# A change to a kernel

A Trainium2 kernel in raw Bass. Each change is traced through the code before it is run; then its result is given, and at the end why.

## The inputs

From the reference program:

~~~python
kernel_name = 'mk_seq_preln_d1_jaxref_r4_e9fa6a'
~~~

The reference program's inputs, by name, type and shape:

~~~text
L0_attn_x: float32 [2, 2048, 256]
L0_attn_Wq: float32 [256, 256]
L0_attn_bq: float32 [256]
L0_attn_Wk: float32 [256, 256]
L0_attn_bk: float32 [256]
L0_attn_Wv: float32 [256, 256]
L0_attn_bv: float32 [256]
L0_attn_Wo: float32 [256, 256]
L0_attn_bo: float32 [256]
L0_ffn_rW1: float32 [256, 512]
L0_ffn_rb1: float32 [512]
L0_ffn_rW2: float32 [512, 4]
L0_ffn_rb2: float32 [4]
L0_ffn_We1: float32 [4, 256, 1024]
L0_ffn_be1: float32 [4, 1024]
L0_ffn_We2: float32 [4, 1024, 256]
L0_ffn_be2: float32 [4, 256]
~~~

## The kernel

This version passes the check below. Parts that the changes do not touch are left out, as marked.

~~~python
from contextlib import ExitStack
import numpy as np
import concourse.bass as bass
from concourse import mybir
F32 = mybir.dt.float32
F32R = mybir.dt.float32r
BF16 = mybir.dt.bfloat16
ALU = mybir.AluOpType
ACT = mybir.ActivationFunctionType
AXIS = mybir.AxisListType
P = 128
BATCH, SEQ, DIM = 2, 2048, 256
HEADS = 16
HD = DIM // HEADS
TOKENS = BATCH * SEQ
TILES = TOKENS // P
BT = 4
BLOCK = BT * P
BLOCKS = TOKENS // BLOCK
BPS = SEQ // BLOCK
ST = SEQ // P
KD = DIM // P
NHEADS = BATCH * HEADS
EXPERTS, HIDDEN, RHID = 4, 1024, 512
MH = HIDDEN // P
MR = RHID // P
JUMP, LOCAL_STRENGTH, WINDOW, EPS = 0.6, 0.4, 3, 1e-10
LN_EPS = 1e-5
PIECES = 3
PIECE_RUNS = (3, 2, 1)
STACK = HD * sum(PIECE_RUNS)
SROWS = STACK + PIECES
WIN = P + 2 * WINDOW
BAND = BT * WIN + 2 * WINDOW
LOOK = 20
SHIFT_AT = 13
QUAD = 32
GATE_STEPS = 13
def ds(start, size):
    return bass.ds(start, size)
def twice(engine, pairs, body):
    with engine.Fori(0, pairs - 1) as i:
        body(i, False)
    body(pairs - 1, True)
# ... lines 45 to 51 left out
def project(nc, ctx, dram, keep):
    def sb(name, shape, dt=F32):
        return ctx.enter_context(nc.sbuf_tensor(name, shape, dt))
    def sem(name):
        return ctx.enter_context(nc.semaphore(name))
    x_sb, v_sb, ident = keep["x"], keep["v"], keep["ident"]
# ... lines 58 to 70 left out
    psum = ctx.enter_context(nc.psum_tensor("psum_project", [P, 8, BLOCK], F32))
# ... lines 72 to 74 left out
    const_in, const_set = sem("const_in"), sem("const_set")
# ... lines 76 to 91 left out
    pairs = BLOCKS // 2
    CONSTS = 9
    block = ctx.enter_context(nc.Block())
    @block.sync
    def _(sp):
        for dst, src in (
            (ident[:], dram["ident"]), (keep["jump"][:], dram["jump"]),
            (w["q"][:], dram["wqT"].rearrange("(k p) n -> p k n", p=P)),
            (w["k"][:], dram["wkT"].rearrange("(k p) n -> p k n", p=P)),
            (w["v"][:], dram["wvT"].rearrange("(k p) n -> p k n", p=P)),
            (bias_qk[:, 0, :], dram["bq"]),
            (bias_qk[:, 1, :], dram["bk"]),
            (bias_v[:], dram["bv"].rearrange("(o f) -> o f", o=1).partition_broadcast(P)),
            (bias_o[:], dram["bo"].rearrange("(o f) -> o f", o=1).partition_broadcast(P)),
        ):
            sp.dma_start(dst, src).then_inc(const_in, 16)
        with sp.Fori(0, pairs) as i:
            for u in range(2):
                t = (2 * i + u) * BT
                sp.wait_ge(x_in[u], 16 * i)
                sp.dma_start(x_sb[:, ds(t, BT), :],
                             dram["x"].rearrange("(n p) f -> p n f", p=P)[:, ds(t, BT), :]).then_inc(x_in[u], 16)
        with sp.Fori(0, pairs) as i:
            for u in range(2):
                blk = 2 * i + u
                for qk in range(2):
                    for m in range(KD):
                        sp.wait_ge(piece3[m], 2 * blk + qk + 1)
                        head = (blk // BPS) * HEADS + m * (HEADS // KD)
                        for c in range(PIECES):
                            dst = dram["qk_pieces"][qk, ds(head, HEADS // KD), c, :, ds((blk % BPS) * BLOCK, BLOCK)]
                            sp.dma_start(dst, pieces[u][:, qk, c, m, :]).then_inc(stored[u], 16)
        for u in range(2):
            sp.wait_ge(stored[u], 16 * 2 * KD * PIECES * pairs)
    @block.gpsimd
    def _(pool):
        nc.gpsimd.memset(half[:], -0.5).then_inc(const_set, 1)
        nc.gpsimd.memset(v_sb[:, :, 0, :], 0.0).then_inc(const_set, 1)
        nc.gpsimd.memset(v_sb[:, :, ST + 1, :], 0.0).then_inc(const_set, 1)
        pool.wait_ge(const_set, 3)
        def rstds(i, last):
            for u in range(2):
                pool.wait_ge(var_ready[u], i + 1)
                nc.gpsimd.tensor_tensor(rstd[u][:], var[u][:], half[:], ALU.pow).then_inc(rstd_ready[u], 1)
        with pool.Fori(0, pairs) as i:
            rstds(i, False)
        pool.wait_ge(const_in, 16 * CONSTS)
        for u in range(2):
            pool.wait_ge(xn_ready[u], pairs)
        nc.gpsimd.tensor_tensor(x_sb[:], x_sb[:], bias_o[:].unsqueeze(1).broadcast_to([P, TILES, DIM]),
                                ALU.add).then_inc(const_set, 1)
    @block.vector
    def _(dve):
        STEPS = 2
# ... lines 146 to 194 left out
        def body(i, last):
            norm(i, 1)
            normalise(i, 1)
            evacuate(i, 0)
            if not last:
                norm(i + 1, 0)
                normalise(i + 1, 0)
            evacuate(i, 1)
        twice(dve, pairs, body)
    @block.scalar
    def _(act):
        act.wait_ge(const_in, 16 * CONSTS)
        def copy_T(i, u):
            act.wait_ge(t_ready[u], i + 1)
            nc.scalar.activation(xnT[u][:], ps_t[u], ACT.Copy).then_inc(xnT_ready[u], 1)
        def first_pieces(i, u):
            blk = 2 * i + u
            act.wait_ge(stored[u], 16 * 2 * KD * PIECES * i)
            for qk in range(2):
                for m in range(KD):
                    act.wait_ge(qk_ready[m], 2 * blk + qk + 1)
                    nc.scalar.activation(pieces[u][:, qk, 0, m, :], ps_qk[m], ACT.Identity,
                                         bias=bias_qk[:, qk, m:m + 1]).then_inc(piece1[m], 1)
        copy_T(0, 0)
        def body(i, last):
            copy_T(i, 1)
            first_pieces(i, 0)
            if not last:
                copy_T(i + 1, 0)
            first_pieces(i, 1)
        twice(act, pairs, body)
    @block.tensor
    def _(pe):
        pe.wait_ge(const_in, 16 * CONSTS)
        def transposes(i, u):
            pe.wait_ge(xn_ready[u], i + 1)
            pe.wait_ge(xnT_ready[u], i)
            for k in range(KD):
                for t in range(BT):
                    last = nc.tensor.transpose(ps_t[u][:, k, t * P:(t + 1) * P],
                                               xn[u][:, t, k * P:(k + 1) * P], ident[:])
            last.then_inc(t_ready[u], 1)
        def products(i, u):
            blk = 2 * i + u
            pe.wait_ge(xnT_ready[u], i + 1)
            for vb in range(2):
                pe.wait_ge(v_read[vb], blk)
                for t in range(2):
                    for k in range(KD):
                        last = nc.tensor.matmul(ps_v[vb][:, t * DIM:(t + 1) * DIM],
                                                xnT[u][:, k, (2 * vb + t) * P:(2 * vb + t + 1) * P],
                                                w["v"][:, k, :], start=k == 0, stop=k == KD - 1)
                last.then_inc(v_ready[vb], 1)
            for qk in range(2):
                for m in range(KD):
                    pe.wait_ge(qk_read[m], 2 * blk + qk)
                    for k in range(KD):
                        last = nc.tensor.matmul(ps_qk[m], w["qk"[qk]][:, k, m * P:(m + 1) * P], xnT[u][:, k, :],
                                                start=k == 0, stop=k == KD - 1)
                    last.then_inc(qk_ready[m], 1)
        transposes(0, 0)
        def body(i, last):
            transposes(i, 1)
            products(i, 0)
            if not last:
                transposes(i + 1, 0)
            products(i, 1)
        twice(pe, pairs, body)
def attend(nc, ctx, dram, keep):
    def sb(name, shape, dt=F32):
        return ctx.enter_context(nc.sbuf_tensor(name, shape, dt))
    def sem(name):
        return ctx.enter_context(nc.semaphore(name))
# ... lines 268 to 282 left out
    psum = ctx.enter_context(nc.psum_tensor("psum_attend", [P, 8, BLOCK], F32))
# ... lines 284 to 288 left out
    CH = BPS
# ... lines 290 to 303 left out
    pairs = NHEADS // 2
    LOADS = 2 * len(PIECE_RUNS)
    PV_OPEN = 2
    POOL_SET = 6
    block = ctx.enter_context(nc.Block())
    @block.sync
    def _(sp):
        def load(q_stack, k_stack, n, signal):
            row = 0
            for j, run in enumerate(PIECE_RUNS):
                span = slice(row, row + run * HD)
                sp.dma_start(q_stack[span, :], dram["qk_pieces"][0, ds(n, 1), 0:run, :, :].squeeze(0)
                             ).then_inc(signal, 16)
                sp.dma_start(k_stack[span, :], dram["qk_pieces"][1, ds(n, 1), j:j + 1, :, :].squeeze(0)
                             .broadcast_to([run, HD, SEQ])).then_inc(signal, 16)
                row += run * HD
        def load_shift(m, u):
            sp.wait_ge(shift_copied, m + 1)
            for c in range(PIECES):
                sp.dma_start(score_q[u][STACK + c:STACK + c + 1, :].rearrange("o (t q) -> o t q", q=P),
                             shift_row[c * ST:(c + 1) * ST, :]).then_inc(shift_in[u], 16)
        load(max_q[0], max_k[0], 0, max_in[0])
        load(score_q[0], score_k[0], 0, score_in[0])
        load(max_q[1], max_k[1], 1, max_in[1])
        load(score_q[1], score_k[1], 1, score_in[1])
        load_shift(0, 0)
        def body(i, last):
            for u in range(2):
                n = 2 * i + u
                if not last:
                    sp.wait_ge(m_ready, 2 * ST * (n + 1))
                    load(max_q[u], max_k[u], n + 2, max_in[u])
                if not (last and u):
                    load_shift(n + 1, 1 - u)
                if not last:
                    sp.wait_ge(s_ready, CH * ST * (n + 1))
                    load(score_q[u], score_k[u], n + 2, score_in[u])
        twice(sp, pairs, body)
    @block.gpsimd
    def _(pool):
        for u in range(2):
            nc.gpsimd.memset(v_ones[u][:], 1.0).then_inc(ones_set, 1)
            pool.wait_ge(ones_set, 2 * u + 1)
            nc.gpsimd.memset(score_k[u][STACK:SROWS, :], 1.0).then_inc(ones_set, 1)
            pool.wait_ge(ones_set, 2 * u + 2)
        nc.gpsimd.tensor_copy(ident16[:], ident[:]).then_inc(ones_set, 1)
        pool.wait_ge(ones_set, 5)
        nc.gpsimd.memset(heads_sb[:], 1.0).then_inc(o_copied, 1)
        pool.wait_ge(o_copied, 1)
        def stage(n, u):
            nc.gpsimd.tensor_copy(v_ones[u][:, :, 0:HD], v_sb[:, ds(n, 1), 1:ST + 1, :].squeeze(1)
                                  ).then_inc(v_in, 1)
        stage(0, 0)
        pool.wait_ge(v_in, 1)
        stage(1, 1)
        with pool.Fori(0, pairs - 1) as i:
            for u in range(2):
                n = 2 * i + u
                pool.wait_ge(pv_done, ST * (n + 1) + PV_OPEN)
                pool.wait_ge(v_in, n + 2)
                stage(n + 2, u)
# ... lines 365 to 402 left out
        def body(i, last):
            for u in range(2):
                n = 2 * i + u
                for kb in range(ST):
                    ahead = kb + LOOK - ST
                    if not (last and u + ahead // ST > 0):
                        maxima(ST * (n + 1) + ahead, ahead % ST)
                    if kb == 1:
                        normalise(n)
                    if ahead == ST - 1 and not (last and u):
                        split_shift(n + 1)
# ... lines 414 to 416 left out
    def _(act):
        act.sem_inc(pv_done, PV_OPEN)
        act.sem_inc(tok_used, 1)
        def exp(n, kb, c):
            j = CH * kb + c
            act.wait_ge(s_ready, CH * ST * n + j + 1)
            if c == 0:
                act.wait_ge(pv_done, ST * n + kb - 1 + PV_OPEN)
            nc.scalar.activation(probs[kb % 2][:, c * BLOCK:(c + 1) * BLOCK], ps_s[j % 3], ACT.Exp,
                                 scale=float(HD) ** -0.5).then_inc(exp_done, 1)
        def copy_shift(m):
            act.wait_ge(shift_tr, m + 1)
            nc.scalar.activation(shift_row[:], ps_shift, ACT.Copy).then_inc(shift_copied, 1)
        def copy_tok(n):
            act.wait_ge(tok_used, n + 1)
            act.wait_ge(o_tr, n + 1)
            nc.scalar.activation(heads_tok[:], ps_tr, ACT.Copy).then_inc(tok_copied, 1)
        copy_shift(0)
        for c in range(CH):
            exp(0, 0, c)
        def body(i, last):
            for u in range(2):
                n = 2 * i + u
                for kb in range(1, ST):
                    exp(n, kb, 0)
                    if kb == 1:
                        copy_tok(n)
                    if kb == SHIFT_AT + 1 and not (last and u):
                        act.wait_ge(shift_in[u], 16 * PIECES * (i + 1))
                        copy_shift(n + 1)
                    for c in range(1, CH):
                        exp(n, kb, c)
                if not (last and u):
                    for c in range(CH):
                        exp(n + 1, 0, c)
                act.wait_ge(o_tr, n + 1)
                act.wait_ge(pv_done, ST * (n + 1) + PV_OPEN)
                nc.scalar.activation(heads_sb[:], ps_o, ACT.Copy).then_inc(o_copied, 1)
        twice(act, pairs, body)
        copy_tok(NHEADS)
    @block.tensor
    def _(pe):
# ... lines 459 to 484 left out
        def transpose_shift(m):
            wait_apart(pe, count, shift_ready, m + 1, ones_set, POOL_SET - 1)
            nc.tensor.transpose(ps_shift, shift[:].rearrange("p c t -> p (c t)"), ident16[:]).then_inc(shift_tr, 1)
        def transpose_heads(n):
            pe.wait_ge(o_copied, n + 1)
# ... lines 490 to 507 left out
        for c in range(CH):
            scores(0, 0, 0, c)
        def body(i, last):
            for u in range(2):
                n = 2 * i + u
                pe.wait_ge(v_in, n + 1)
                for kb in range(ST):
                    ahead = kb + LOOK - ST
                    g, mu = ST * (n + 1) + ahead, (u + 1 + ahead // ST) % 2
                    more_maxima = not (last and u + ahead // ST > 0)
                    more_scores = not (last and u == 1 and kb == ST - 1)
                    nxt = (n, kb + 1, u) if kb < ST - 1 else (n + 1, 0, 1 - u)
                    if ahead == ST and more_maxima:
                        pe.wait_ge(max_in[mu], 16 * LOADS * (i + 2))
                    if kb == ST - 1 and more_scores:
                        pe.wait_ge(score_in[1 - u], 16 * LOADS * (i + 1 + u))
                        pe.wait_ge(shift_in[1 - u], 16 * PIECES * (i + 1 + u))
                    if more_scores:
                        scores(*nxt, 0)
                    if more_maxima:
                        maxima(g, ahead % ST, mu, 0)
                    if kb == 0:
                        pe.wait_ge(m_read, 2 * g if more_maxima else 2 * ST * NHEADS)
                        transpose_heads(n)
                    if kb == SHIFT_AT and not (last and u):
                        pe.wait_ge(m_read, 2 * g if more_maxima else 2 * ST * NHEADS)
                        transpose_shift(n + 1)
                    if more_scores:
                        for c in range(1, CH):
                            scores(*nxt, c)
                    if more_maxima:
                        if kb == 0:
                            pe.wait_ge(tok_copied, n + 1)
                        if kb == SHIFT_AT:
                            pe.wait_ge(shift_copied, n + 2)
                        maxima(g, ahead % ST, mu, 1)
                    values(n, kb, u)
# ... lines 545 to 547 left out
def route(nc, ctx, dram, keep):
    def sb(name, shape, dt=F32):
        return ctx.enter_context(nc.sbuf_tensor(name, shape, dt))
    def sem(name):
        return ctx.enter_context(nc.semaphore(name))
    x_sb, v_sb, o_sb, ident, jump = (keep[n] for n in ("x", "v", "o", "ident", "jump"))
# ... lines 554 to 573 left out
    psum = ctx.enter_context(nc.psum_tensor("psum_route", [P, 8, BLOCK], F32))
# ... lines 575 to 578 left out
    const_in, half_set = sem("route_const_in"), sem("half_set")
    w_hi, w_lo = sem("w_r1_hi_set"), sem("w_r1_lo_set")
# ... lines 581 to 585 left out
    xn_ready, t_ready, hi_ready, lo_ready = (sem(n) for n in ("route_xn", "route_t", "hi_ready", "lo_ready"))
# ... lines 587 to 589 left out
    CONSTS = 4
# ... lines 591 to 598 left out
    def _(sp):
        for dst, src in ((w_r1, dram["rW1"].rearrange("(k p) n -> p k n", p=P)),
                         (w_o[:], dram["woT"].rearrange("(k p) n -> p k n", p=P)),
                         (w_r2[:], dram["rW2"].rearrange("(k p) n -> p k n", p=P)),
                         (b_r1[:], dram["rb1"])):
            sp.dma_start(dst, src).then_inc(const_in, 16)
        with sp.Fori(0, BLOCKS) as i:
            sp.wait_ge(a_ready[KD - 1], i)
            sp.dma_start(band[:], dram["band"][ds(i % BPS, 1)].squeeze(0)).then_inc(band_in, 16)
    @block.gpsimd
    def _(pool):
        nc.gpsimd.memset(half[:], -0.5).then_inc(half_set, 1)
        pool.wait_ge(half_set, 1)
        with pool.Fori(0, BLOCKS) as i:
            pool.wait_ge(var_ready, i + 1)
            nc.gpsimd.tensor_tensor(rstd[:], var[:], half[:], ALU.pow).then_inc(rstd_ready, 1)
    @block.scalar
    def _(act):
        def stage(i):
            heads, kt = (i // BPS) * HEADS, (i % BPS) * BT
            act.wait_ge(a_ready[KD - 1], i)
            def tiles(src, at, n):
                return src[:, ds(heads, HEADS), ds(at, n), :].rearrange("p h t d -> p t h d")
            def to(dst):
                return dst[:].rearrange("p t (h d) -> p t h d", d=HD)
            nc.scalar.activation(to(o_st), tiles(o_sb[:, 1:NHEADS + 1], kt, BT), ACT.Copy)
            nc.scalar.activation(to(v_st), tiles(v_sb, kt + 1, BT), ACT.Copy)
            for p0, p1, at in ((0, 64, kt + BT + 1), (64, 96, kt + BT + 1), (96, P, kt)):
                last = nc.scalar.activation(v_halo[p0:p1, :].rearrange("p (h d) -> p h d", d=HD),
                                            v_sb[p0:p1, ds(heads, HEADS), ds(at, 1), :].squeeze(2), ACT.Copy)
            last.then_inc(staged, 1)
        def first(i):
            for m in range(KD):
                act.wait_ge(a_ready[m], i + 1)
                if m == 0:
                    act.wait_ge(o_ready, i)
                nc.scalar.activation(attnT[:, m, :], ps_a[m], ACT.Copy).then_inc(a_copied[m], 1)
        def second(i):
            act.wait_ge(t_ready, i + 1)
            nc.scalar.activation(xT_hi[:, :, ds(i * BLOCK, BLOCK)], ps_t, ACT.Copy).then_inc(hi_ready, 1)
            for m in range(MR):
                act.wait_ge(r_ready[m], i + 1)
                nc.scalar.activation(rh[:, m, :], ps_r[m % 2], ACT.Gelu, bias=b_r1[:, m:m + 1]
                                     ).then_inc(rh_ready[m], 1)
            act.wait_ge(lg_ready, i + 1)
            nc.scalar.activation(logitsT[:], ps_r[0], ACT.Copy).then_inc(lg_copied, 1)
        act.wait_ge(const_in, 16 * CONSTS)
        nc.scalar.activation(w_r1_hi[:], w_r1, ACT.Copy).then_inc(w_hi, 1)
        act.wait_ge(w_lo, 1)
        stage(0)
        first(0)
        with act.Fori(0, BLOCKS - 1) as i:
            stage(i + 1)
            first(i + 1)
            second(i)
        second(BLOCKS - 1)
    @block.vector
    def _(dve):
        count = dve.alloc_register("route_count")
        dve.wait_ge(w_hi, 1)
        nc.vector.tensor_tensor(w_r1_lo[:], w_r1, w_r1_hi[:].bitcast(F32), ALU.subtract).then_inc(w_lo, 1)
        def first(i):
            tiles = ds(i * BT, BT)
            dve.wait_ge(o_ready, i + 1)
            nc.vector.tensor_tensor(x_sb[:, tiles, :].rearrange("p t f -> p (t f)"),
                                    ps_w.rearrange("p b f -> p (b f)"),
                                    x_sb[:, tiles, :].rearrange("p t f -> p (t f)"), ALU.add).then_inc(residual, 1)
            wait_apart(dve, count, residual, i + 1, w_lo, 1)
            for t in range(BT):
                last = nc.vector.bn_stats(stats[:, t, :], x_sb[:, ds(i * BT + t, 1), :].squeeze(1))
            last.then_inc(stat_step, 1)
            wait_apart(dve, count, stat_step, 2 * i + 1, w_lo, 1)
            for t in range(BT):
                last = nc.vector.bn_aggr(mv[:, t, :], stats[:, t, :])
            last.then_inc(stat_step, 1)
            dve.wait_ge(stat_step, 2 * i + 2)
            nc.vector.tensor_scalar_add(var[:], mv[:, :, 1], LN_EPS).then_inc(var_ready, 1)
            dve.wait_ge(rstd_ready, i + 1)
            dve.wait_ge(t_ready, i)
            for t in range(BT):
                last = nc.vector.tensor_scalar(xn[:, t, :], x_sb[:, ds(i * BT + t, 1), :].squeeze(1),
                                               mv[:, t, 0:1], rstd[:, t:t + 1], ALU.subtract, ALU.mult)
            last.then_inc(xn_ready, 1)
        def second(i):
            cols = ds(i * BLOCK, BLOCK)
            dve.wait_ge(hi_ready, i + 1)
            nc.vector.tensor_tensor(xT_lo[:, :, cols], ps_t, xT_hi[:, :, cols].bitcast(F32), ALU.subtract
                                    ).then_inc(lo_ready, 1)
            dve.wait_ge(lg_tr, i + 1)
            nc.vector.tensor_reduce(logits[:, ds(i * BT, BT), :],
                                    ps_r[1].rearrange("p (c j e) -> p c e j", c=BT, j=MR)[:, :, 0:EXPERTS, :],
                                    axis=AXIS.X, op=ALU.add).then_inc(lg_read, 1)
        first(0)
        with dve.Fori(0, BLOCKS - 1) as i:
            first(i + 1)
            second(i)
        second(BLOCKS - 1)
    @block.tensor
    def _(pe):
        pe.wait_ge(const_in, 16 * CONSTS)
        pe.wait_ge(w_lo, 1)
        def first(i):
            pe.wait_ge(band_in, 16 * (i + 1))
# ... lines 702 to 726 left out
        def second(i):
            pe.wait_ge(xn_ready, i + 1)
            pe.wait_ge(lo_ready, i)
            for k in range(KD):
                for t in range(BT):
                    last = nc.tensor.transpose(ps_t[:, k, t * P:(t + 1) * P], xn[:, t, k * P:(k + 1) * P], ident[:])
            last.then_inc(t_ready, 1)
            pe.wait_ge(lo_ready, i + 1)
            cols = ds(i * BLOCK, BLOCK)
            for m in range(MR):
# ... lines 737 to 760 left out
def experts(nc, ctx, dram, keep):
    def sb(name, shape, dt=F32):
        return ctx.enter_context(nc.sbuf_tensor(name, shape, dt))
    def sem(name):
        return ctx.enter_context(nc.semaphore(name))
    x_sb, xT_hi, xT_lo, logits = (keep[n] for n in ("x", "xT_hi", "xT_lo", "logits"))
    raw1 = sb("raw1", [P, KD, HIDDEN])
    raw2 = sb("raw2", [P, MH, DIM])
    w1 = [(sb(f"w1_hi{u}", [P, KD, HIDDEN], F32R), sb(f"w1_lo{u}", [P, KD, HIDDEN], F32R)) for u in range(2)]
    w2 = [(sb(f"w2_hi{u}", [P, MH, DIM], F32R), sb(f"w2_lo{u}", [P, MH, DIM], F32R)) for u in range(2)]
    b1 = sb("b1", [P, EXPERTS, MH])
    b2 = sb("b2", [P, EXPERTS, DIM])
    b_r2 = sb("b_r2", [P, EXPERTS])
    before = sb("before", [P, 2, EXPERTS, EXPERTS])
    h = [sb(f"h{c}", [P, BLOCK]) for c in range(2)]
    h_hi = [sb(f"h_hi{c}", [P, BLOCK], F32R) for c in range(4)]
    h_lo = [sb(f"h_lo{c}", [P, BLOCK], F32R) for c in range(4)]
    NT = [P, TILES]
    top = sb("top", NT)
    prob = sb("prob", [P, TILES, EXPERTS])
    cmp = [sb(f"cmp{c}", [P, TILES, EXPERTS, EXPERTS]) for c in range(1)]
    cmp.append(h[0][:].rearrange("p (t e j) -> p t e j", e=EXPERTS, j=EXPERTS))
    rank = sb("rank", [P, TILES, EXPERTS])
    gate = sb("gate", [P, TILES, EXPERTS])
    psum = ctx.enter_context(nc.psum_tensor("psum_experts", [P, 8, BLOCK], F32))
    ps_h = [psum[:, c, :] for c in range(2)]
    ps_y = [psum[:, 2 + t, 0:DIM] for t in range(BT)]
    const_in = sem("expert_const_in")
    raw_in, hi_set, lo_set = sem("raw_in"), sem("weights_hi"), sem("weights_lo")
    gate_step, shifted, exp_ready = sem("gate_step"), sem("shifted"), sem("exp_ready")
    h_ready = [sem(f"h_ready{c}") for c in range(2)]
    gelu_done = [sem(f"gelu_done{c}") for c in range(2)]
    h_hi_ready = sem("h_hi_ready")
    h_lo_ready = [sem(f"h_lo_ready{c}") for c in range(2)]
    h_used = [sem(f"h_used{c}") for c in range(4)]
    y_ready = [sem(f"y_ready{t}") for t in range(BT - 1)]
    y_read = [sem(f"y_read{t}") for t in range(BT)]
    acc_done, out_stored = sem("acc_done"), sem("out_stored")
    CONSTS = 4
    block = ctx.enter_context(nc.Block())
    @block.sync
    def _(sp):
        for e in range(EXPERTS):
            sp.wait_ge(lo_set, 2 * e)
            sp.dma_start(raw1[:], dram["We1"][e].rearrange("(k p) n -> p k n", p=P)).then_inc(raw_in, 16)
            sp.dma_start(raw2[:], dram["We2"][e].rearrange("(k p) n -> p k n", p=P)).then_inc(raw_in, 16)
            if e == 0:
                for dst, src in ((b1[:], dram["be1"]), (b2[:], dram["be2"].rearrange("(o e) f -> o e f", o=1)
                                                        .partition_broadcast(P)),
                                 (b_r2[:], dram["rb2"].rearrange("(o e) -> o e", o=1).partition_broadcast(P)),
                                 (before[:], dram["before"].rearrange("(o c) e j -> o c e j", o=1)
                                  .partition_broadcast(P))):
                    sp.dma_start(dst, src).then_inc(const_in, 16)
        with sp.Fori(0, BLOCKS) as i:
            sp.wait_ge(acc_done, (EXPERTS - 1) * BLOCKS + i + 1)
            sp.dma_start(dram["out"].rearrange("(n p) f -> p n f", p=P)[:, ds(i * BT, BT), :],
                         x_sb[:, ds(i * BT, BT), :]).then_inc(out_stored, 16)
        sp.wait_ge(out_stored, 16 * BLOCKS)
    @block.gpsimd
    def _(pool):
        for e in range(1, EXPERTS):
            pool.wait_ge(raw_in, 32 * (e + 1))
            if e >= 2:
                pool.wait_ge(h_used[3], 2 * BLOCKS * (e - 1))
            for n, (raw, w) in enumerate(((raw1, w1), (raw2, w2))):
                nc.gpsimd.tensor_copy(w[e % 2][0][:], raw[:]).then_inc(hi_set, 1)
                pool.wait_ge(hi_set, 2 * e + n + 1)
                nc.gpsimd.tensor_tensor(w[e % 2][1][:], raw[:], w[e % 2][0][:].bitcast(F32), ALU.subtract
                                        ).then_inc(lo_set, 1)
                pool.wait_ge(lo_set, 2 * e + n + 1)
    @block.scalar
    def _(act):
        act.wait_ge(shifted, 1)
        nc.scalar.activation(prob[:], prob[:], ACT.Exp).then_inc(exp_ready, 1)
        act.wait_ge(raw_in, 32)
        for n, (raw, w) in enumerate(((raw1, w1), (raw2, w2))):
            nc.scalar.activation(w[0][0][:], raw[:], ACT.Copy).then_inc(hi_set, 1)
        act.wait_ge(const_in, 16 * CONSTS)
        act.wait_ge(gate_step, GATE_STEPS)
        for e in range(EXPERTS):
            with act.Fori(0, BLOCKS) as b:
                n = e * BLOCKS + b
                for m in range(MH):
                    act.wait_ge(h_ready[m % 2], MH // 2 * n + m // 2 + 1)
                    act.wait_ge(h_lo_ready[m % 2], MH // 2 * n + m // 2)
                    nc.scalar.activation(h[m % 2][:], ps_h[m % 2], ACT.Gelu, bias=b1[:, e, m:m + 1]
                                         ).then_inc(gelu_done[m % 2], 1)
    @block.vector
    def _(dve):
        done = [0]
        def gate_op(instruction):
            instruction.then_inc(gate_step, 1)
            done[0] += 1
            dve.wait_ge(gate_step, done[0])
        per_tile = [P, TILES, EXPERTS]
        pairs = [P, TILES, EXPERTS, EXPERTS]
        dve.wait_ge(const_in, 16 * CONSTS)
        gate_op(nc.vector.tensor_tensor(logits[:], logits[:], b_r2[:].unsqueeze(1).broadcast_to(per_tile), ALU.add))
        gate_op(nc.vector.tensor_reduce(top[:], logits[:], axis=AXIS.X, op=ALU.max))
        nc.vector.tensor_tensor(prob[:], logits[:], top[:].unsqueeze(2).broadcast_to(per_tile), ALU.subtract
                                ).then_inc(shifted, 1)
        dve.wait_ge(exp_ready, 1)
        gate_op(nc.vector.tensor_reduce(top[:], prob[:], axis=AXIS.X, op=ALU.add))
        gate_op(nc.vector.reciprocal(top[:], top[:]))
        gate_op(nc.vector.tensor_tensor(prob[:], prob[:], top[:].unsqueeze(2).broadcast_to(per_tile), ALU.mult))
        p_j, p_e = prob[:].unsqueeze(2).broadcast_to(pairs), prob[:].unsqueeze(3).broadcast_to(pairs)
        for c, op in enumerate((ALU.is_gt, ALU.is_ge)):
            scratch = cmp[c] if c else cmp[c][:]
            gate_op(nc.vector.tensor_tensor(scratch, p_j, p_e, op))
            gate_op(nc.vector.tensor_tensor(scratch, scratch, before[:, c].unsqueeze(1).broadcast_to(pairs),
                                            ALU.mult))
        gate_op(nc.vector.tensor_tensor(cmp[1], cmp[1], cmp[0][:], ALU.add))
        gate_op(nc.vector.tensor_reduce(rank[:], cmp[1], axis=AXIS.X, op=ALU.add))
        gate_op(nc.vector.tensor_scalar(rank[:], rank[:], 1.5, None, ALU.is_lt))
        gate_op(nc.vector.tensor_tensor(gate[:], prob[:], rank[:], ALU.mult))
        assert done[0] == GATE_STEPS
        for n, (raw, w) in enumerate(((raw1, w1), (raw2, w2))):
            dve.wait_ge(hi_set, n + 1)
            nc.vector.tensor_tensor(w[0][1][:], raw[:], w[0][0][:].bitcast(F32), ALU.subtract).then_inc(lo_set, 1)
        def halves(n, m):
            s = MH * n + m
            dve.wait_ge(gelu_done[m % 2], MH // 2 * n + m // 2 + 1)
            dve.wait_ge(h_used[m % 4], MH // 4 * n + m // 4)
            nc.vector.tensor_copy(h_hi[m % 4][:], h[m % 2][:]).then_inc(h_hi_ready, 1)
            dve.wait_ge(h_hi_ready, s + 1)
            nc.vector.tensor_tensor(h_lo[m % 4][:], h[m % 2][:], h_hi[m % 4][:].bitcast(F32), ALU.subtract
                                    ).then_inc(h_lo_ready[m % 2], 1)
        def accumulate(e, b):
            n = e * BLOCKS + b
            dve.wait_ge(acc_done, n)
            for t in range(BT):
                acc, g = x_sb[:, ds(b * BT + t, 1), :].squeeze(1), gate[:, ds(b * BT + t, 1), e]
                if t < BT - 1:
                    dve.wait_ge(y_ready[t], n + 1)
                else:
                    dve.wait_ge(h_used[3], 2 * (n + 1))
                nc.vector.scalar_tensor_tensor(acc, ps_y[t], g, acc, ALU.mult, ALU.add).then_inc(y_read[t], 1)
            for t in range(BT):
                acc, g = x_sb[:, ds(b * BT + t, 1), :].squeeze(1), gate[:, ds(b * BT + t, 1), e]
                dve.wait_ge(y_read[t], n + 1)
                last = nc.vector.scalar_tensor_tensor(acc, b2[:, e, :], g, acc, ALU.mult, ALU.add)
            last.then_inc(acc_done, 1)
        halves(0, 0)
        for e in range(EXPERTS):
            def body(b, last):
                n = e * BLOCKS + b
                for m in range(1, MH):
                    halves(n, m)
                if not (last and e == EXPERTS - 1):
                    halves(n + 1, 0)
                accumulate(e, b)
            twice(dve, BLOCKS, body)
    @block.tensor
    def _(pe):
        def hidden(e, b, m):
            n = e * BLOCKS + b
            pe.wait_ge(gelu_done[m % 2], MH // 2 * n + m // 2)
            feats, cols = slice(m * P, (m + 1) * P), ds(b * BLOCK, BLOCK)
            hi, lo = w1[e % 2]
            terms = [(w, xs, k) for w, xs in ((hi, xT_hi), (hi, xT_lo), (lo, xT_hi)) for k in range(KD)]
            for j, (w, xs, k) in enumerate(terms):
                last = nc.tensor.matmul(ps_h[m % 2], w[:, k, feats], xs[:, k, cols],
                                        start=j == 0, stop=j == len(terms) - 1)
            last.then_inc(h_ready[m % 2], 1)
        def output(e, b, m):
            n = e * BLOCKS + b
            hi, lo = w2[e % 2]
            pe.wait_ge(h_lo_ready[m % 2], MH // 2 * n + m // 2 + 1)
            for t in range(BT):
                toks = slice(t * P, (t + 1) * P)
                if m == 0:
                    pe.wait_ge(y_read[t], n)
                terms = ((h_hi, hi), (h_hi, lo), (h_lo, hi))
                for j, (hs, w) in enumerate(terms):
                    last = nc.tensor.matmul(ps_y[t], hs[m % 4][:, toks], w[:, m, :],
                                            start=m == 0 and j == 0, stop=m == MH - 1 and j == 2)
                if t == BT - 1:
                    last.then_inc(h_used[m % 4], 1)
                elif m == MH - 1:
                    last.then_inc(y_ready[t], 1)
        pe.wait_ge(lo_set, 1)
        hidden(0, 0, 0)
        pe.wait_ge(lo_set, 2)
        for e in range(EXPERTS):
            def body(b, last):
                for m in range(MH):
                    if m < MH - 1:
                        hidden(e, b, m + 1)
                    elif not last:
                        hidden(e, b + 1, 0)
                    elif e < EXPERTS - 1:
                        pe.wait_ge(lo_set, 2 * (e + 2))
                        hidden(e + 1, 0, 0)
                    output(e, b, m)
            twice(pe, BLOCKS, body)
def program(nc, dram):
    with ExitStack() as whole:
        def sb(name, shape, dt=F32):
            return whole.enter_context(nc.sbuf_tensor(name, shape, dt))
# ... lines 960 to 963 left out
        dram["qk_pieces"] = nc.dram_tensor("qk_pieces", (2, NHEADS, PIECES, HD, SEQ), BF16, kind="Internal").ap()
        with ExitStack() as tokens:
            keep["v"] = tokens.enter_context(nc.sbuf_tensor("v_sb", [P, NHEADS, ST + 2, HD], F32))
            keep["o"] = tokens.enter_context(nc.sbuf_tensor("o_sb", [P, NHEADS + 1, ST, HD], F32))
# ... lines 968 to 970 left out
            for n in ("xT_hi", "xT_lo"):
                keep[n] = whole.enter_context(nc.sbuf_tensor(n, [P, KD, TOKENS], F32R, side="right"))
# ... lines 973 to 994 left out
def kernel(**inputs):
# ... lines 996 to 1016 left out
    dram = {n: nc.dram_tensor(f"in_{n}", v.shape, mybir.dt.from_np(v.dtype), kind="ExternalInput").ap()
            for n, v in arrays.items()}
    dram["out"] = nc.dram_tensor("out", (TOKENS, DIM), F32, kind="ExternalOutput").ap()
# ... lines 1020 to 1023 left out
~~~

## The check

Each version is built for the chip and then run in the instruction-level simulator with its race detector on. The run must end, and the outputs must be finite and agree with the reference within bounds. A version can fail by a data race, a semaphore race, a deadlock, NaN or inf, wrong values, a read of memory that it has not written, or a refusal by the build. The simulator fills memory that was never written with NaN and refuses most reads of bytes that still belong to an earlier tile.

## Change 1, to the kernel above

~~~diff
--- before.py
+++ after.py
@@ -763,6 +763,7 @@
         return ctx.enter_context(nc.sbuf_tensor(name, shape, dt))
     def sem(name):
         return ctx.enter_context(nc.semaphore(name))
+    LAG, PS_H, H, HALVES, Y = 2, 4, 2, 4, 2
     x_sb, xT_hi, xT_lo, logits = (keep[n] for n in ("x", "xT_hi", "xT_lo", "logits"))
     raw1 = sb("raw1", [P, KD, HIDDEN])
     raw2 = sb("raw2", [P, MH, DIM])
@@ -772,79 +773,99 @@
     b2 = sb("b2", [P, EXPERTS, DIM])
     b_r2 = sb("b_r2", [P, EXPERTS])
     before = sb("before", [P, 2, EXPERTS, EXPERTS])
-    h = [sb(f"h{c}", [P, BLOCK]) for c in range(2)]
-    h_hi = [sb(f"h_hi{c}", [P, BLOCK], F32R) for c in range(4)]
-    h_lo = [sb(f"h_lo{c}", [P, BLOCK], F32R) for c in range(4)]
-    NT = [P, TILES]
-    top = sb("top", NT)
+    h = [sb(f"h{c}", [P, BLOCK]) for c in range(H)]
+    h_hi = [sb(f"h_hi{c}", [P, BLOCK], F32R) for c in range(HALVES)]
+    h_lo = [sb(f"h_lo{c}", [P, BLOCK], F32R) for c in range(HALVES)]
+    top = sb("top", [P, TILES])
     prob = sb("prob", [P, TILES, EXPERTS])
-    cmp = [sb(f"cmp{c}", [P, TILES, EXPERTS, EXPERTS]) for c in range(1)]
-    cmp.append(h[0][:].rearrange("p (t e j) -> p t e j", e=EXPERTS, j=EXPERTS))
+    beaten = sb("beaten", [P, TILES, EXPERTS, EXPERTS])
+    level = h[H - 1][:].rearrange("p (t e j) -> p t e j", e=EXPERTS, j=EXPERTS)
     rank = sb("rank", [P, TILES, EXPERTS])
     gate = sb("gate", [P, TILES, EXPERTS])
     psum = ctx.enter_context(nc.psum_tensor("psum_experts", [P, 8, BLOCK], F32))
-    ps_h = [psum[:, c, :] for c in range(2)]
-    ps_y = [psum[:, 2 + t, 0:DIM] for t in range(BT)]
+    ps_h = [psum[:, c, :] for c in range(PS_H)]
+    ps_y = [[psum[:, PS_H + 2 * u + t // 2, (t % 2) * DIM:(t % 2 + 1) * DIM] for t in range(BT)] for u in range(Y)]
+    CUT1, CUT2 = 4, 2
+    cols = [slice(c * HIDDEN // CUT1, (c + 1) * HIDDEN // CUT1) for c in range(CUT1)]
+    rows = [slice(c * MH // CUT2, (c + 1) * MH // CUT2) for c in range(CUT2)]
+    parts = ([(raw1[:, :, s], w1[0][0][:, :, s], w1[0][1][:, :, s]) for s in cols] +
+             [(raw2[:, s, :], w2[0][0][:, s, :], w2[0][1][:, s, :]) for s in rows])
     const_in = sem("expert_const_in")
+    logits_in = sem("logits_consts_in")
+    part_in = [sem(f"part_in{c}") for c in range(CUT1 + CUT2)]
+    part_hi, part_lo = sem("part_hi"), sem("part_lo")
     raw_in, hi_set, lo_set = sem("raw_in"), sem("weights_hi"), sem("weights_lo")
     gate_step, shifted, exp_ready = sem("gate_step"), sem("shifted"), sem("exp_ready")
-    h_ready = [sem(f"h_ready{c}") for c in range(2)]
-    gelu_done = [sem(f"gelu_done{c}") for c in range(2)]
-    h_hi_ready = sem("h_hi_ready")
-    h_lo_ready = [sem(f"h_lo_ready{c}") for c in range(2)]
-    h_used = [sem(f"h_used{c}") for c in range(4)]
-    y_ready = [sem(f"y_ready{t}") for t in range(BT - 1)]
-    y_read = [sem(f"y_read{t}") for t in range(BT)]
+    h_ready = sem("h_ready")
+    gelu_done = sem("gelu_done")
+    hi_ready = sem("h_hi_ready")
+    lo_ready = sem("h_lo_ready")
+    h_used = sem("h_used")
+    y_ready = sem("y_ready")
+    y_read = sem("y_read")
     acc_done, out_stored = sem("acc_done"), sem("out_stored")
-    CONSTS = 4
+    pairs = BLOCKS // 2
     block = ctx.enter_context(nc.Block())
     @block.sync
     def _(sp):
-        for e in range(EXPERTS):
-            sp.wait_ge(lo_set, 2 * e)
-            sp.dma_start(raw1[:], dram["We1"][e].rearrange("(k p) n -> p k n", p=P)).then_inc(raw_in, 16)
-            sp.dma_start(raw2[:], dram["We2"][e].rearrange("(k p) n -> p k n", p=P)).then_inc(raw_in, 16)
-            if e == 0:
-                for dst, src in ((b1[:], dram["be1"]), (b2[:], dram["be2"].rearrange("(o e) f -> o e f", o=1)
-                                                        .partition_broadcast(P)),
-                                 (b_r2[:], dram["rb2"].rearrange("(o e) -> o e", o=1).partition_broadcast(P)),
-                                 (before[:], dram["before"].rearrange("(o c) e j -> o c e j", o=1)
-                                  .partition_broadcast(P))):
-                    sp.dma_start(dst, src).then_inc(const_in, 16)
-        with sp.Fori(0, BLOCKS) as i:
-            sp.wait_ge(acc_done, (EXPERTS - 1) * BLOCKS + i + 1)
-            sp.dma_start(dram["out"].rearrange("(n p) f -> p n f", p=P)[:, ds(i * BT, BT), :],
-                         x_sb[:, ds(i * BT, BT), :]).then_inc(out_stored, 16)
+        def all_partitions(name, pattern):
+            return dram[name].rearrange(pattern, o=1).partition_broadcast(P)
+        we1 = [dram["We1"][e].rearrange("(k p) n -> p k n", p=P) for e in range(EXPERTS)]
+        we2 = [dram["We2"][e].rearrange("(k p) n -> p k n", p=P) for e in range(EXPERTS)]
+        for c, s in enumerate(cols):
+            sp.dma_start(raw1[:, :, s], we1[0][:, :, s]).then_inc(part_in[c], 16)
+            if c == 0:
+                sp.dma_start(b_r2[:], all_partitions("rb2", "(o e) -> o e")).then_inc(logits_in, 16)
+                sp.dma_start(b1[:], dram["be1"]).then_inc(const_in, 16)
+        sp.dma_start(before[:], all_partitions("before", "(o c) e j -> o c e j")).then_inc(const_in, 16)
+        for c, s in enumerate(rows):
+            sp.dma_start(raw2[:, s, :], we2[0][:, s, :]).then_inc(part_in[CUT1 + c], 16)
+        sp.dma_start(b2[:], all_partitions("be2", "(o e) f -> o e f")).then_inc(const_in, 16)
+        for e in range(1, EXPERTS):
+            if e == 1:
+                sp.wait_ge(part_lo, CUT1 + CUT2)
+            else:
+                sp.wait_ge(lo_set, 2 * (e - 1))
+            sp.dma_start(raw1[:], we1[e]).then_inc(raw_in, 16)
+            sp.dma_start(raw2[:], we2[e]).then_inc(raw_in, 16)
+        with sp.Fori(0, BLOCKS) as b:
+            sp.wait_ge(acc_done, (EXPERTS - 1) * BLOCKS + b + 1)
+            sp.dma_start(dram["out"].rearrange("(n p) f -> p n f", p=P)[:, ds(b * BT, BT), :],
+                         x_sb[:, ds(b * BT, BT), :]).then_inc(out_stored, 16)
         sp.wait_ge(out_stored, 16 * BLOCKS)
     @block.gpsimd
     def _(pool):
         for e in range(1, EXPERTS):
-            pool.wait_ge(raw_in, 32 * (e + 1))
+            pool.wait_ge(raw_in, 32 * e)
             if e >= 2:
-                pool.wait_ge(h_used[3], 2 * BLOCKS * (e - 1))
+                pool.wait_ge(h_used, MH * BLOCKS * (e - 1) + HALVES)
             for n, (raw, w) in enumerate(((raw1, w1), (raw2, w2))):
                 nc.gpsimd.tensor_copy(w[e % 2][0][:], raw[:]).then_inc(hi_set, 1)
-                pool.wait_ge(hi_set, 2 * e + n + 1)
+                pool.wait_ge(hi_set, 2 * (e - 1) + n + 1)
                 nc.gpsimd.tensor_tensor(w[e % 2][1][:], raw[:], w[e % 2][0][:].bitcast(F32), ALU.subtract
                                         ).then_inc(lo_set, 1)
-                pool.wait_ge(lo_set, 2 * e + n + 1)
+                pool.wait_ge(lo_set, 2 * (e - 1) + n + 1)
     @block.scalar
     def _(act):
+        act.sem_inc(lo_ready, H)
+        def hi(c):
+            raw, w_hi, w_lo = parts[c]
+            act.wait_ge(part_in[c], 16)
+            nc.scalar.activation(w_hi, raw, ACT.Copy).then_inc(part_hi, 1)
         act.wait_ge(shifted, 1)
         nc.scalar.activation(prob[:], prob[:], ACT.Exp).then_inc(exp_ready, 1)
-        act.wait_ge(raw_in, 32)
-        for n, (raw, w) in enumerate(((raw1, w1), (raw2, w2))):
-            nc.scalar.activation(w[0][0][:], raw[:], ACT.Copy).then_inc(hi_set, 1)
-        act.wait_ge(const_in, 16 * CONSTS)
+        for c in range(CUT1 + CUT2):
+            hi(c)
+        act.wait_ge(const_in, 16 * 3)
         act.wait_ge(gate_step, GATE_STEPS)
         for e in range(EXPERTS):
             with act.Fori(0, BLOCKS) as b:
-                n = e * BLOCKS + b
                 for m in range(MH):
-                    act.wait_ge(h_ready[m % 2], MH // 2 * n + m // 2 + 1)
-                    act.wait_ge(h_lo_ready[m % 2], MH // 2 * n + m // 2)
-                    nc.scalar.activation(h[m % 2][:], ps_h[m % 2], ACT.Gelu, bias=b1[:, e, m:m + 1]
-                                         ).then_inc(gelu_done[m % 2], 1)
+                    s = MH * (e * BLOCKS + b) + m
+                    act.wait_ge(h_ready, s + 1)
+                    act.wait_ge(lo_ready, s + 1)
+                    nc.scalar.activation(h[m % H][:], ps_h[m % PS_H], ACT.Gelu, bias=b1[:, e, m:m + 1]
+                                         ).then_inc(gelu_done, 1)
     @block.vector
     def _(dve):
         done = [0]
@@ -852,107 +873,126 @@
             instruction.then_inc(gate_step, 1)
             done[0] += 1
             dve.wait_ge(gate_step, done[0])
+        def lo(c):
+            raw, w_hi, w_lo = parts[c]
+            dve.wait_ge(part_hi, c + 1)
+            nc.vector.tensor_tensor(w_lo, raw, w_hi.bitcast(F32), ALU.subtract).then_inc(part_lo, 1)
+        dve.sem_inc(h_used, HALVES)
         per_tile = [P, TILES, EXPERTS]
-        pairs = [P, TILES, EXPERTS, EXPERTS]
-        dve.wait_ge(const_in, 16 * CONSTS)
+        versus = [P, TILES, EXPERTS, EXPERTS]
+        dve.wait_ge(logits_in, 16)
         gate_op(nc.vector.tensor_tensor(logits[:], logits[:], b_r2[:].unsqueeze(1).broadcast_to(per_tile), ALU.add))
         gate_op(nc.vector.tensor_reduce(top[:], logits[:], axis=AXIS.X, op=ALU.max))
         nc.vector.tensor_tensor(prob[:], logits[:], top[:].unsqueeze(2).broadcast_to(per_tile), ALU.subtract
                                 ).then_inc(shifted, 1)
+        for c in range(CUT1):
+            lo(c)
+        dve.wait_ge(const_in, 16 * 3)
         dve.wait_ge(exp_ready, 1)
         gate_op(nc.vector.tensor_reduce(top[:], prob[:], axis=AXIS.X, op=ALU.add))
         gate_op(nc.vector.reciprocal(top[:], top[:]))
         gate_op(nc.vector.tensor_tensor(prob[:], prob[:], top[:].unsqueeze(2).broadcast_to(per_tile), ALU.mult))
-        p_j, p_e = prob[:].unsqueeze(2).broadcast_to(pairs), prob[:].unsqueeze(3).broadcast_to(pairs)
-        for c, op in enumerate((ALU.is_gt, ALU.is_ge)):
-            scratch = cmp[c] if c else cmp[c][:]
+        p_j, p_e = prob[:].unsqueeze(2).broadcast_to(versus), prob[:].unsqueeze(3).broadcast_to(versus)
+        for c, (scratch, op) in enumerate(((beaten[:], ALU.is_gt), (level, ALU.is_ge))):
             gate_op(nc.vector.tensor_tensor(scratch, p_j, p_e, op))
-            gate_op(nc.vector.tensor_tensor(scratch, scratch, before[:, c].unsqueeze(1).broadcast_to(pairs),
+            gate_op(nc.vector.tensor_tensor(scratch, scratch, before[:, c].unsqueeze(1).broadcast_to(versus),
                                             ALU.mult))
-        gate_op(nc.vector.tensor_tensor(cmp[1], cmp[1], cmp[0][:], ALU.add))
-        gate_op(nc.vector.tensor_reduce(rank[:], cmp[1], axis=AXIS.X, op=ALU.add))
+        gate_op(nc.vector.tensor_tensor(beaten[:], beaten[:], level, ALU.add))
+        gate_op(nc.vector.tensor_reduce(rank[:], beaten[:], axis=AXIS.X, op=ALU.add))
         gate_op(nc.vector.tensor_scalar(rank[:], rank[:], 1.5, None, ALU.is_lt))
         gate_op(nc.vector.tensor_tensor(gate[:], prob[:], rank[:], ALU.mult))
         assert done[0] == GATE_STEPS
-        for n, (raw, w) in enumerate(((raw1, w1), (raw2, w2))):
-            dve.wait_ge(hi_set, n + 1)
-            nc.vector.tensor_tensor(w[0][1][:], raw[:], w[0][0][:].bitcast(F32), ALU.subtract).then_inc(lo_set, 1)
+        for c in range(CUT2):
+            lo(CUT1 + c)
         def halves(n, m):
             s = MH * n + m
-            dve.wait_ge(gelu_done[m % 2], MH // 2 * n + m // 2 + 1)
-            dve.wait_ge(h_used[m % 4], MH // 4 * n + m // 4)
-            nc.vector.tensor_copy(h_hi[m % 4][:], h[m % 2][:]).then_inc(h_hi_ready, 1)
-            dve.wait_ge(h_hi_ready, s + 1)
-            nc.vector.tensor_tensor(h_lo[m % 4][:], h[m % 2][:], h_hi[m % 4][:].bitcast(F32), ALU.subtract
-                                    ).then_inc(h_lo_ready[m % 2], 1)
-        def accumulate(e, b):
+            dve.wait_ge(gelu_done, s + 1 + PS_H)
+            dve.wait_ge(h_used, s + 1)
+            nc.vector.tensor_copy(h_hi[m % HALVES][:], h[m % H][:]).then_inc(hi_ready, 1)
+            dve.wait_ge(hi_ready, s + 1)
+            nc.vector.tensor_tensor(h_lo[m % HALVES][:], h[m % H][:], h_hi[m % HALVES][:].bitcast(F32),
+                                    ALU.subtract).then_inc(lo_ready, 1)
+        def accumulate(e, b, u):
             n = e * BLOCKS + b
-            dve.wait_ge(acc_done, n)
+            if e > 0:
+                dve.wait_ge(acc_done, n - BLOCKS + 1)
             for t in range(BT):
                 acc, g = x_sb[:, ds(b * BT + t, 1), :].squeeze(1), gate[:, ds(b * BT + t, 1), e]
-                if t < BT - 1:
-                    dve.wait_ge(y_ready[t], n + 1)
-                else:
-                    dve.wait_ge(h_used[3], 2 * (n + 1))
-                nc.vector.scalar_tensor_tensor(acc, ps_y[t], g, acc, ALU.mult, ALU.add).then_inc(y_read[t], 1)
+                if t == 0:
+                    dve.wait_ge(y_ready, n + 1)
+                elif t == 2:
+                    dve.wait_ge(h_used, MH * (n + 1) + HALVES)
+                nc.vector.scalar_tensor_tensor(acc, ps_y[u][t], g, acc, ALU.mult, ALU.add).then_inc(y_read, 1)
             for t in range(BT):
                 acc, g = x_sb[:, ds(b * BT + t, 1), :].squeeze(1), gate[:, ds(b * BT + t, 1), e]
-                dve.wait_ge(y_read[t], n + 1)
+                dve.wait_ge(y_read, BT * n + t + 1 + BT * Y)
                 last = nc.vector.scalar_tensor_tensor(acc, b2[:, e, :], g, acc, ALU.mult, ALU.add)
             last.then_inc(acc_done, 1)
-        halves(0, 0)
+        for m in range(LAG):
+            halves(0, m)
         for e in range(EXPERTS):
-            def body(b, last):
-                n = e * BLOCKS + b
-                for m in range(1, MH):
-                    halves(n, m)
-                if not (last and e == EXPERTS - 1):
-                    halves(n + 1, 0)
-                accumulate(e, b)
-            twice(dve, BLOCKS, body)
+            def body(i, last):
+                for u in range(2):
+                    b = 2 * i + u
+                    n = e * BLOCKS + b
+                    for m in range(LAG, MH):
+                        halves(n, m)
+                    if not (last and u and e == EXPERTS - 1):
+                        for m in range(LAG):
+                            halves(n + 1, m)
+                    accumulate(e, b, u)
+            twice(dve, pairs, body)
     @block.tensor
     def _(pe):
+        pe.sem_inc(gelu_done, PS_H)
+        pe.sem_inc(y_read, BT * Y)
         def hidden(e, b, m):
-            n = e * BLOCKS + b
-            pe.wait_ge(gelu_done[m % 2], MH // 2 * n + m // 2)
-            feats, cols = slice(m * P, (m + 1) * P), ds(b * BLOCK, BLOCK)
+            s = MH * (e * BLOCKS + b) + m
+            pe.wait_ge(gelu_done, s + 1)
+            feats, toks = slice(m * P, (m + 1) * P), ds(b * BLOCK, BLOCK)
             hi, lo = w1[e % 2]
             terms = [(w, xs, k) for w, xs in ((hi, xT_hi), (hi, xT_lo), (lo, xT_hi)) for k in range(KD)]
             for j, (w, xs, k) in enumerate(terms):
-                last = nc.tensor.matmul(ps_h[m % 2], w[:, k, feats], xs[:, k, cols],
+                last = nc.tensor.matmul(ps_h[m % PS_H], w[:, k, feats], xs[:, k, toks],
                                         start=j == 0, stop=j == len(terms) - 1)
-            last.then_inc(h_ready[m % 2], 1)
-        def output(e, b, m):
+            last.then_inc(h_ready, 1)
+        def output(e, b, u, m):
             n = e * BLOCKS + b
             hi, lo = w2[e % 2]
-            pe.wait_ge(h_lo_ready[m % 2], MH // 2 * n + m // 2 + 1)
+            pe.wait_ge(lo_ready, MH * n + m + 1 + H)
+            if m == 0:
+                pe.wait_ge(y_read, BT * (n + 1))
             for t in range(BT):
                 toks = slice(t * P, (t + 1) * P)
-                if m == 0:
-                    pe.wait_ge(y_read[t], n)
-                terms = ((h_hi, hi), (h_hi, lo), (h_lo, hi))
-                for j, (hs, w) in enumerate(terms):
-                    last = nc.tensor.matmul(ps_y[t], hs[m % 4][:, toks], w[:, m, :],
-                                            start=m == 0 and j == 0, stop=m == MH - 1 and j == 2)
+                for j, (hs, w) in enumerate(((h_hi, hi), (h_hi, lo), (h_lo, hi))):
+                    last = nc.tensor.matmul(ps_y[u][t], hs[m % HALVES][:, toks], w[:, m, :],
+                                            start=m == 0 and j == 0 and t % 2 == 0,
+                                            stop=m == MH - 1 and j == 2 and t % 2 == 1)
                 if t == BT - 1:
-                    last.then_inc(h_used[m % 4], 1)
-                elif m == MH - 1:
-                    last.then_inc(y_ready[t], 1)
-        pe.wait_ge(lo_set, 1)
-        hidden(0, 0, 0)
-        pe.wait_ge(lo_set, 2)
+                    last.then_inc(h_used, 1)
+                elif t == 1 and m == MH - 1:
+                    last.then_inc(y_ready, 1)
+        for m in range(LAG):
+            pe.wait_ge(part_lo, m * P // (HIDDEN // CUT1) + 1)
+            hidden(0, 0, m)
         for e in range(EXPERTS):
-            def body(b, last):
-                for m in range(MH):
-                    if m < MH - 1:
-                        hidden(e, b, m + 1)
-                    elif not last:
-                        hidden(e, b + 1, 0)
-                    elif e < EXPERTS - 1:
-                        pe.wait_ge(lo_set, 2 * (e + 2))
-                        hidden(e + 1, 0, 0)
-                    output(e, b, m)
-            twice(pe, BLOCKS, body)
+            def body(i, last):
+                for u in range(2):
+                    b = 2 * i + u
+                    ends = last and u == 1
+                    for m in range(MH):
+                        if m < MH - LAG:
+                            hidden(e, b, m + LAG)
+                        elif not ends:
+                            hidden(e, b + 1, m + LAG - MH)
+                        elif e < EXPERTS - 1:
+                            if m == MH - LAG:
+                                pe.wait_ge(lo_set, 2 * (e + 1))
+                            hidden(e + 1, 0, m + LAG - MH)
+                        output(e, b, u, m)
+            if e == 0:
+                pe.wait_ge(part_lo, CUT1 + CUT2)
+            twice(pe, pairs, body)
 def program(nc, dram):
     with ExitStack() as whole:
         def sb(name, shape, dt=F32):
~~~

### Trace

1. Hunks in order.
   - Constants LAG=2, PS_H=4, H=2, HALVES=4, Y=2.
   - `cmp` becomes `beaten` plus `level`, a view of `h[1]`.
   - `ps_h` takes PSUM banks 0-3, and `ps_y` packs two 256-column tiles per bank in banks 4-7.
   - `parts`, `cols` and `rows` cut expert 0's weights into 4+2 pieces.
   - Semaphores: `part_in[6]`, `part_hi`, `part_lo` and `logits_in` are new; the per-slot arrays become single counters.
   - sync: loads in pieces, later experts on `raw_in`.
   - gpsimd: rebased `raw_in`, `hi_set`, `lo_set` and `h_used` counts.
   - scalar: `sem_inc(lo_ready, 2)`, pieces, Gelu over `h[m % 2]`.
   - vector: `sem_inc(h_used, 4)`, pieces, gate, `halves`, `accumulate` by parity.
   - tensor: `sem_inc(gelu_done, 4)`, `sem_inc(y_read, 8)`, hidden two chunks ahead.

2. Names. `parts` uses `w1`, `w2` and `raw1`, made above it. The vector block renames its list to `versus`, so `pairs` stays 4 for `twice`. `hidden` names its token slice `toks`, so the outer `cols` is not shadowed. `w_hi.bitcast(F32)` on a slice has the same form as `xT_hi[:, :, cols].bitcast(F32)`. SBUF does not grow: `beaten` replaces `cmp0` byte for byte.

3. Loads. Does any wait accept a partial DMA? Each `part_in[c]` and `logits_in` carries one DMA and is waited at 16. `const_in` carries b1, before and b2, waited at 48, their full total. The Trainium skill (DMA page) says only the full count means that data has landed, and these are full counts. `raw_in` reaches 32 for expert 1. Expert 2's DMAs are issued after `lo_set` 2, which Pool posts after its wait at 32. Expert 3's follow `lo_set` 4.

4. Raw reuse. The first overwrite of raw1 and raw2 waits for `part_lo` 6. DVE posts that after `lo(5)`, and each `lo(c)` waited for `part_hi` c+1, after ACT's own read. Both readers are finished.

5. Startup cycle? DVE posts `shifted` and then waits for `part_hi` 1..4. ACT waits for `shifted`, runs Exp, then hi(0)..hi(5), needing only DMAs. DVE next waits for 48 and `exp_ready`, both reachable. Gate steps are 2+3+4+4=13, equal to GATE_STEPS, and ACT needs 13 before any Gelu. The last reader of `level` is step 10, so Gelu's write of `h[1]` comes after it. `top` is rewritten only after `exp_ready`, which follows the subtract that read it.

6. Early hidden. m=0 and m=1 read columns 0-255; 0//256+1 = 1 and 128//256+1 = 1, and piece 0 is columns 0-255. ACT and DVE may still be writing columns from 256 up in both k rows. These bytes are interleaved with the read ones but disjoint. m=2 and later come after `part_lo` 6, and so do the w2 reads.

7. PSUM hidden slots. Hidden s waits for `gelu_done` >= s+1, where 4 are seeded: s=0..3 pass at once, and s=4 needs 5, so Gelu 0 has read bank 0. At s=255 it needs 256, hence Gelu 251. Gelu s waits for `h_ready` s+1. No bank has both engines in it.

8. h slots. Gelu s waits for `lo_ready` >= s+1 with 2 seeded: s=2 needs 3, so low half 0 is done and `h[0]` is free. DVE waits for `gelu_done` s+5, meaning Gelu s is finished. `h_hi` and `h_lo` wait for `h_used` s+1 with 4 seeded: s=4 needs 5, so output 0 is done. PE's output s waits for `lo_ready` s+3, so low half s is done. Between copy and subtract DVE waits for `hi_ready` s+1.

9. Could the seeds make a semaphore race? ACT seeds `lo_ready` before its first Gelu, and DVE can increment it only after that Gelu. PE seeds `gelu_done` before its first hidden, which ACT needs. DVE seeds `h_used` before any half that PE needs, and PE seeds `y_read` before any `y_ready`. Each seed is therefore ordered before the other engine's increments, and thereafter one engine increments each. Pool alone now drives `hi_set` and `lo_set`.

10. Shared output bank. At m=0, t=0, j=0 `start` clears bank 4. Tile t=1 never starts. Does its first write add stale data? The Trainium skill (PSUM page) says `first_mm` clears bits over the whole 2 KiB bank on the written quadrants, and a flagless matmul overwrites where the bit is clear. All 128 partitions are written, t=0 sets only columns 0-255, and t=1's j=0 overwrites 256-511. Tiles 2 and 3 do the same in bank 5. At m=1..7 nothing starts, so no partial sum is lost. The closing `stop` is on the odd tile, after the even tile's last matmul.

11. Reading it. `y_ready` is posted on t=1, m=7, after both halves of bank 4. DVE reads t=0 and t=1 while PE may write bank 5, a different bank. t=2 waits for `h_used` 8(n+1)+4, exactly all outputs through block n. Block n+1 uses the other pair of banks. PE waits for `y_read` 4(n+1) with 8 seeded: n=0 and n=1 pass, n=2 needs 12, all four reads of block 0; n=31 needs 128, the reads through block 29.

12. Accumulator ordering. The b2 pass waits for `y_read` 4n+t+9, which is 8+4n+(t+1), exactly its own first add. For e=1, b=0 (n=8) the wait is `acc_done` 1, block 0's previous update; n=31 waits for 24. The store waits for 24+b+1. For e=0 no wait is needed here, since x_sb comes from the previous block. `gate` is covered by DVE's wait at 13.

13. Steady-state cycle? DVE runs halves(n,2..7), halves(n+1,0..1), then accumulate(n). halves(n+1,1) needs outputs through (n,5) (8n+10-4 = 8n+6) and Gelu (n+1,1). PE issues hidden(n+1,1) before output(n,7), after Gelu (n,5), and output(n,5) precedes both. output(n+1,0) needs accumulate(n-1), which DVE issues before halves(n,2). The last trip (i=3, u=1) goes to hidden(e+1,0,0/1); DVE runs matching halves unless e=3.

14. Expert weights. Pool's expert 2 waits for `h_used` 68, i.e. 64 outputs of expert 0, before writing w[0]; expert 3 waits for 132. The skill states matmuls complete in program order, so the earlier w1 reads are over too. PE's wait `lo_set` 2(e+1) is 2, 4, 6 for experts 1, 2, 3; Pool posts 2e after expert e. At the end of e=1 Pool needs only expert 0's outputs, so no cycle.

15. Left-out lines of the other phases are not changed. The riskiest new access is tile t=1's unstarted write in a shared bank, closed by `start=m == 0 and j == 0 and t % 2 == 0` on its neighbour just before. The residual doubt is the disjoint interleaved columns of step 6. The forecast is a pass.

Verdict before the run: it passes the check (chance of passing: 90 in 100).

### Result

The version passed the check.

## Why change 1 passed

A near version failed with a data race:

~~~text
PsumBankConflict: PSUM bank conflict (core 0): DVE READ(psum_experts) and the earlier PE WRITE(psum_experts) both use PSUM bank 4, partitions 0-31, and nothing orders them: the earlier instruction is PE instruction #7194 and engine DVE is only synchronized with PE instructions through #7191.
Prior Instruction I-7598 :  PE Matmult out=[dt.float32@psum_experts_set+2304:[[4096, 128], [1, 256]]] in=[dt.float32r@w2_hi0_set+1792:[[2048, 128], [1, 256]], dt.float32r@h_lo3_set+128:[[512, 128], [1, 128]]] start_tensor_calc=False stop_tensor_calc=True tile_size=(128, 128) tile_position=(0, 0)  update:S[y_ready]++1
[cut]
~~~

From that version to this one:

~~~diff
--- before.py
+++ after.py
@@ -919,7 +919,7 @@
             for t in range(BT):
                 acc, g = x_sb[:, ds(b * BT + t, 1), :].squeeze(1), gate[:, ds(b * BT + t, 1), e]
-                if t < BT - 1:
-                    dve.wait_ge(y_ready, (BT - 1) * n + t + 1)
-                else:
+                if t == 0:
+                    dve.wait_ge(y_ready, n + 1)
+                elif t == 2:
                     dve.wait_ge(h_used, MH * (n + 1) + HALVES)
                 nc.vector.scalar_tensor_tensor(acc, ps_y[u][t], g, acc, ALU.mult, ALU.add).then_inc(y_read, 1)
@@ -971,5 +971,5 @@
                 if t == BT - 1:
                     last.then_inc(h_used, 1)
-                elif m == MH - 1:
+                elif t == 1 and m == MH - 1:
                     last.then_inc(y_ready, 1)
         for m in range(LAG):
~~~

The tightest place is the packing of two output tiles into one PSUM bank. `ps_y` puts t=0 and t=1 in bank 4 for u=0, so PE's write of t=1 must finish before DVE reads t=0. Two lines ensure this: PE posts `y_ready` only under `elif t == 1 and m == MH - 1`, and DVE waits for n+1 at t == 0. The t == 2 wait on `h_used` does the same for t=2 and t=3.

The near version posted after every tile but the last and waited for `(BT - 1) * n + t + 1`. At t=0 only tile 0 was then known to be done. The message shows this: offset 2304 = 4·512 + 256 is bank 4, tile t=1, and `w2_hi0_set+1792` = 7·256 is m=7. DVE was synchronized through #7191, while #7194 is three matmuls later, the three terms of t=1. The reader is named only as a DVE READ of bank 4; likely it is the `scalar_tensor_tensor` on t=0.

The deciding rule is in the message and in the Trainium skill's PSUM page: two engines may not be in one bank and quadrant at once, even at disjoint columns. The page says that on the chip such a read mostly returns wrong data.

The trace in hindsight. The forecast was right. Step 11 decided it: `y_ready` comes after both halves of bank 4, t=2 waits for 8(n+1)+4, and n=2 needs 12 − 8 = 4 reads. Step 10 closed the separate question of the written bits. Step 15 names t=1's unstarted write as the riskiest access; the near run shows the DVE read beside it failing, which step 11 had already closed. The pass settles, in the simulator, step 6's doubt about disjoint interleaved columns. No step on the experts phase rested on left-out lines.

To carry over. When a change packs two matmul output tiles into one PSUM bank and the same quadrants, check that the reader of the first tile waits for the last write to the bank in those quadrants, or that PE's later write there waits for that read, and, if the two tiles' accumulation groups are open at once, that only the bank's first matmul has `start`.
